# A change to a kernel

A Trainium2 kernel in raw Bass. Each change is traced through the code before it is run; then its result is given, and at the end why.

## The inputs

From the reference program:

~~~python
kernel_name = 'mk_adj_ffn_d4_adj_256_16a8cf'
~~~

The reference program's inputs, by name, type and shape:

~~~text
x: float32 [2708, 256]
adj: float32 [2708, 2708]
L0_gnn_W: float32 [256, 512]
L0_ffn_router_w: float32 [32, 256]
L0_ffn_router_b: float32 [32]
L0_ffn_W1: float32 [32, 256, 64]
L0_ffn_b1: float32 [32, 64]
L0_ffn_W2: float32 [32, 64, 256]
L0_ffn_b2: float32 [32, 256]
L1_gnn_W1: float32 [256, 256]
L1_gnn_b1: float32 [256]
L1_gnn_W2: float32 [256, 256]
L1_gnn_b2: float32 [256]
L1_gnn_W3: float32 [256, 256]
L1_gnn_b3: float32 [256]
L1_gnn_g1: float32 [256]
L1_gnn_be1: float32 [256]
L1_gnn_g2: float32 [256]
L1_gnn_be2: float32 [256]
L1_gnn_g3: float32 [256]
L1_gnn_be3: float32 [256]
L1_ffn_gate_w: float32 [256, 8]
L1_ffn_gate_b: float32 [8]
L1_ffn_W1: float32 [8, 256, 512]
L1_ffn_b1: float32 [8, 512]
L1_ffn_W2: float32 [8, 512, 256]
L1_ffn_b2: float32 [8, 256]
L2_gnn_W_proj: float32 [256, 256]
L2_gnn_b_proj: float32 [256]
L2_gnn_W_gcn: float32 [256, 256]
L2_gnn_b_gcn: float32 [256]
L2_ffn_Wg: float32 [256, 8]
L2_ffn_bg: float32 [8]
L2_ffn_bias: float32 [8]
L2_ffn_W1: float32 [8, 256, 512]
L2_ffn_b1: float32 [8, 512]
L2_ffn_W2: float32 [8, 512, 256]
L2_ffn_b2: float32 [8, 256]
L3_gnn_Wm: float32 [256, 256]
L3_gnn_al: float32 [64]
L3_gnn_ar: float32 [64]
L3_ffn_sW1: float32 [256, 256]
L3_ffn_sb1: float32 [256]
L3_ffn_sW2: float32 [256, 128]
L3_ffn_sb2: float32 [128]
L3_ffn_sW3: float32 [128, 256]
L3_ffn_sb3: float32 [256]
L3_ffn_eW1: float32 [4, 256, 128]
L3_ffn_eb1: float32 [4, 128]
L3_ffn_eW2: float32 [4, 128, 64]
L3_ffn_eb2: float32 [4, 64]
L3_ffn_eW3: float32 [4, 64, 256]
L3_ffn_eb3: float32 [4, 256]
L3_ffn_gW: float32 [256, 4]
L3_ffn_gb: float32 [4]
~~~

## The kernel

This version passes the check below. Parts that the changes do not touch are left out, as marked.

~~~python
from contextlib import ExitStack
import numpy as np
import concourse.bass as bass
from concourse import mybir
F32 = mybir.dt.float32
F16 = mybir.dt.float16
ALU = mybir.AluOpType
ACT = mybir.ActivationFunctionType
AX = mybir.AxisListType
N = 2708
D = 256
P = 128
KT = -(-N // P)
NP = KT * P
FT = D // P
CH = 6
CW = 452
NC = CH * CW
# ... lines 19 to 23 left out
HEADS, HF = 4, 64
THIRD = 2 * CW
# ... lines 26 to 31 left out
E1, H1 = 8, 512
# ... lines 33 to 54 left out
ST = 512
SLOT = KT * P
HS = D + 2
def build(nc, io):
    ctx = ExitStack()
    with ctx:
        def sb(name, shape, dt=F32):
            return ctx.enter_context(nc.sbuf_tensor(name, shape, dt))
        def sem(name):
# ... lines 64 to 66 left out
        XX = sb("XX", [P, KT * D])
        R2 = sb("R2", [P, KT * (HS + D) // 2])
        BIG = sb("BIG", [P, 7 * SLOT + 2048])
        YG = 7 * SLOT
        x = X1[:, :].rearrange("p (t d) -> p t d", t=KT)
        nrow = X2[:, :].rearrange("p (t d) -> p t d", t=KT)
        xT = X2[:, :].rearrange("p (f n) -> p f n", f=FT)
        XH = XX[:, 0:NP].bitcast(F16).rearrange("p (f n) -> p f n", f=FT)
        XL = XX[:, NP:2 * NP].bitcast(F16).rearrange("p (f n) -> p f n", f=FT)
# ... lines 76 to 79 left out
        def pslot(u):
            return BIG[:, u * SLOT:(u + 1) * SLOT].bitcast(F16).rearrange("p (h k c) -> p h k c", h=2, k=KT)
        def aslot(u):
            return BIG[:, u * SLOT:(u + 1) * SLOT].rearrange("p (k c) -> p k c", k=KT)
        wstage = BIG[:, YG:YG + 2048].rearrange("p (u n) -> p u n", u=4)
        yg1 = BIG[:, YG:YG + 1024].rearrange("p (u n) -> p u n", u=4)
        yg2 = BIG[:, YG:YG + 2048].rearrange("p (u a n) -> p u a n", u=4, a=2)
        gbe = BIG[:, YG:YG + 1536].rearrange("p (l w n) -> p l w n", l=3, w=2)
# ... lines 88 to 93 stand in the diff
        many = sb("many", [1, 1], I32)
        many_f = sb("many_f", [P, 4])
        cnt = sb("cnt", [P, KT])
# ... lines 97 to 105 left out
        b2h = sb("b2h", [P, 4, D], F16)
        b2l = sb("b2l", [P, 4, D], F16)
# ... lines 108 to 138 left out
        gm = sb("gm", [P, 2, HEADS])
# ... lines 140 to 144 left out
        xt = sb("xt", [P, 4, 4, P], F16)
        row = sb("row", [P, 3, 2 * D], F16)
        meanf = yln[:, 0, 0:P]
        ps = ctx.enter_context(nc.psum_tensor("ps", [P, 8, 512], F32))
        scratch = nc.dram_tensor("adj_split", (KT, P, 2, KT, P), F16).ap()
# ... lines 150 to 153 left out
        later = nc.dram_tensor("experts_split", (2, 2, P, 4 * E1 * H1), F16).ap()
# ... lines 155 to 166 left out
        def work(at, n, dt=F32):
# ... lines 168 to 172 left out
        hh = work(2560, 512, F16).rearrange("p (u t n) -> p u t n", u=2, t=4)
        hl = work(3072, 512, F16).rearrange("p (u t n) -> p u t n", u=2, t=4)
        yo = work(3584, 1024).rearrange("p (u n) -> p u n", u=4)
# ... lines 176 to 179 left out
        def dyn(start, size):
            return slice(start, start + size) if isinstance(start, int) else bass.DynSlice(start, size)
        sems, counts = {}, {}
        class Stage:
# ... lines 184 to 194 left out
            def at(self, n):
                return self.base[n]
            def end(self, n):
                return self[n], self.base[n] + self.totals[n]
            def wait(self, eng, n, count):
                if count > 0:
                    eng.wait_ge(self[n], self.base[n] + count)
        class Own:
            def __init__(self, name):
                self.sem, self.n = sem(name), 0
            def inc(self, op):
                op.then_inc(self.sem, 1)
                self.n += 1
                return self.n
        dv, ac, po = Own("dve_own"), Own("act_own"), Own("pool_own")
# ... lines 210 to 223 left out
        LC.done = [(LC["ld"], 16 * len(small)), (LC["v"], CONST_DVE)]
# ... lines 225 to 242 left out
        def const_dve(v):
            v.wait_ge(LC["ld"], 16 * len(small))
            v.wait_ge(LC["p"], 3)
            v.tensor_copy(rowh[:, :], rowsf[:, :]).then_inc(LC["v"], 1)
            v.tensor_copy(b2h[:, :, :].rearrange("p a b -> p (a b)"), b2f[:, :]).then_inc(LC["v"], 1)
# ... lines 248 to 253 left out
            v.tensor_tensor(rowl[:, :], rowsf[:, :], rowh[:, :], ALU.subtract).then_inc(LC["v"], 1)
            v.tensor_tensor(b2l[:, :, :].rearrange("p a b -> p (a b)"), b2f[:, :],
                            b2h[:, :, :].rearrange("p a b -> p (a b)"), ALU.subtract).then_inc(LC["v"], 1)
            v.tensor_scalar(padm[:, :], pos1[:, :], float(LAST), None, ALU.is_le).then_inc(LC["v"], 1)
            v.tensor_scalar(padbig[:, :], pos1[:, :], float(LAST), 16384.0, ALU.is_gt, ALU.mult).then_inc(LC["v"], 1)
            v.memset(cnt[:, :], 0.0).then_inc(LC["v"], 1)
            v.memset(dtmp[:, :, :], 0.0).then_inc(LC["v"], 1)
        WS = Stage("w", ld0=0, ld1=0, ld2=0, ld3=0, hi=0, lo=0)
        wblocks = [0]
        class Weights:
            def __init__(self, src, hi, lo, n, width):
                self.src, self.hi, self.lo, self.n, self.width = src, hi, lo, n, width
                self.base = wblocks[0]
                wblocks[0] += n
                self.done = [(WS["lo"], wblocks[0])]
            def at(self, b):
                return slice(b * self.width, (b + 1) * self.width)
            def sp(self, sp):
                for b in range(self.n):
                    m = self.base + b
                    if m >= 4:
                        sp.wait_ge(WS["lo"], m - 3)
                    sp.dma_start(wstage[:, m % 4, 0:self.width], self.src[:, self.at(b)]).then_inc(WS[f"ld{m % 4}"], 16)
            def act(self, act, first=0, last=None):
                for b in range(first, self.n if last is None else last):
                    m = self.base + b
                    act.wait_ge(WS[f"ld{m % 4}"], 16 * (m // 4) + 16)
                    act.activation(self.hi[:, self.at(b)], wstage[:, m % 4, 0:self.width], ACT.Copy).then_inc(WS["hi"], 1)
            def pool(self, pool):
                for b in range(self.n):
                    m = self.base + b
                    pool.wait_ge(WS["hi"], m + 1)
                    pool.tensor_tensor(self.lo[:, self.at(b)], wstage[:, m % 4, 0:self.width], self.hi[:, self.at(b)],
                                       ALU.subtract).then_inc(WS["lo"], 1)
        def fsplit(n):
            return BIG[:, 0:n // 2].bitcast(F16), BIG[:, n // 2:n].bitcast(F16)
        class FromMemory:
            def __init__(self, i, hi, lo, n):
                self.i, self.parts, self.n, self.done = i, (hi, lo), n, []
            def sp(self, sp, sem):
                for c in range(4):
                    at = slice(c * self.n // 4, (c + 1) * self.n // 4)
                    for h in range(2):
                        sp.dma_start(self.parts[h][:, at], later[self.i - 1, h, :, at]).then_inc(sem, 16)
            def act(self, act, first=0, last=None):
                pass
            def pool(self, pool):
                pass
# ... lines 302 to 320 stand in the diff
                    sp.dma_start(later[0, :, :, self.at(b)].rearrange("h p n -> p h n"), self.cut[:, b % 4, :, :])\
# ... lines 322 to 336 stand in the diff
        F = {0: Weights(io["f0"], *fsplit(NF[0]), NF[0] // ST, ST)}
        W[1] = Weights(io["w1"], WH, WLo, 4, WB)
        LATER = LaterWeights()
        for i in (1, 2):
            F[i] = FromMemory(i, *fsplit(NF[i]), NF[i])
            W[i + 1] = Weights(io[f"w{i + 1}"], WH, WLo, 4, WB)
        def stats(v, src, q):
            return dv.inc(v.bn_stats(bst[:, q, :], src))
        def aggregate(v, q):
            return v.bn_aggr(mvt[:, q, :], bst[:, q, :])
        def root_act(act, q, n, s):
            k = ac.inc(act.activation(nrt[:, 5, q:q + n], mvt[:, q:q + n, 1], ACT.Ln, bias=eps[:, 0:1]))
            act.wait_ge(ac.sem, k)
            act.activation(nrt[:, 0, q:q + n], nrt[:, 5, q:q + n], ACT.Exp, scale=-0.5).then_inc(s["le"], 1)
        def root_pool(pool, q, n, s):
            k = po.inc(pool.tensor_scalar(nrt[:, 5, q:q + n], mvt[:, q:q + n, 1], LN_EPS, None, ALU.add))
            pool.wait_ge(po.sem, k)
            pool.tensor_tensor(nrt[:, 0, q:q + n], nrt[:, 5, q:q + n], mhalf[:, 0:n], ALU.pow).then_inc(s["le"], 1)
        def newton(v, q, n, last=True):
            r = nrt[:, 0, q:q + n]
            k = dv.inc(v.scalar_tensor_tensor(nrt[:, 1, q:q + n], mvt[:, q:q + n, 1], LN_EPS, r, ALU.add, ALU.mult))
            v.wait_ge(dv.sem, k)
            k = dv.inc(v.scalar_tensor_tensor(nrt[:, 2, q:q + n], nrt[:, 1, q:q + n], -0.5, r, ALU.mult, ALU.mult))
            v.wait_ge(dv.sem, k)
            op = v.scalar_tensor_tensor(nrt[:, 3, q:q + n], nrt[:, 2, q:q + n], 1.5, r, ALU.add, ALU.mult)
            if not last:
                return op
            v.wait_ge(dv.sem, dv.inc(op))
            return v.scalar_tensor_tensor(nrt[:, 4, q:q + n], mvt[:, q:q + n, 0], -1.0, nrt[:, 3, q:q + n],
                                          ALU.mult, ALU.mult)
# ... lines 367 to 405 left out
        class S0:
            def __init__(self):
                self.st = Stage("seq", tx=PR, xe=PR, ag=PR, le=PR, rs=PR, y=PR, t=PR, xh=PR, xl=PR, mm=PR, xa=PR,
                                hh=PR, hl=PR)
# ... lines 410 to 482 left out
                        v.tensor_tensor(x[:, pair(j), :], x[:, pair(j), :], ps[:, b:b + 2, 0:D], ALU.add).then_inc(s["xa"], 1)
# ... lines 484 to 601 left out
        class C1:
            GR = -(-PR // 2)
# ... lines 604 to 724 left out
        class C2:
            SPREAD = [(c, h) for c in range(2) for h in range(HEADS)]
# ... lines 727 to 803 left out
                        act.activation(self.columns(xT, j), self.tile(j % 2), ACT.Copy).then_inc(s["xe"], 1)
                        s.wait(act, "t", j + 1)
                        act.activation(self.columns(XH, j), self.tile(2 + j % 2), ACT.Copy).then_inc(s["xh"], 1)
# ... lines 807 to 836 left out
        class Rows:
# ... lines 838 to 840 left out
            def totals():
                return dict(rs=KT, y=KT, rh=KT, rl=KT, xv=KT, lg=KT, **{f"sr{u}": 16 * len(range(u, KT, 3)) for u in range(3)})
# ... lines 843 to 861 left out
            def high(self, act, s, t, turned):
                s.wait(act, "rs", t + 1)
                act.activation(yln[:, t % 4, :], x[:, t, :], ACT.Identity, bias=nrt[:, 4, t % 4:t % 4 + 1],
                               scale=nrt[:, 3, t % 4:t % 4 + 1]).then_inc(s["y"], 1)
                if t >= 3:
                    s.wait(act, f"sr{t % 3}", 16 * (t // 3))
                    s.wait(act, "t", turned + t - 2)
                s.wait(act, "y", t + 1)
                act.activation(row[:, t % 3, 0:D], yln[:, t % 4, :], ACT.Copy).then_inc(s["rh"], 1)
            def low(self, v, s, t):
                s.wait(v, "rh", t + 1)
                v.tensor_tensor(row[:, t % 3, D:2 * D], yln[:, t % 4, :], row[:, t % 3, 0:D], ALU.subtract).then_inc(s["rl"], 1)
            def away(self, act, s, t, turned):
                s.wait(act, "t", turned + t + 1)
                s.wait(act, "lg", t - 3)
                act.activation(xt[:, t % 4, :, :].rearrange("p q c -> p (q c)"), ps[:, 2 + t % 2, 0:D].bitcast(F16), ACT.Copy)\
                   .then_inc(s["xv"], 1)
                act.dma_start(xrows[t * P:(t + 1) * P, :], row[:, t % 3, :]).then_inc(s[f"sr{t % 3}"], 16)
        def statistics(v, s, t, q):
            k = stats(v, x[:, t, :], q)
            v.wait_ge(dv.sem, k)
            aggregate(v, q).then_inc(s["ag"], 1)
# ... lines 884 to 887 left out
        class P0:
            def __init__(self, flow):
                self.rows = Rows(E0, 4 * D, ["router_b"])
                self.st = Stage("seq", **{f"d{4 + u}": 16 * len(range(u, KT, 3)) for u in range(3)},
                                **{f"w{u}": 16 * len(range(u, KT, 4)) for u in range(4)},
                                hi=KT, lo=KT, used=KT, ev=KT, ag=KT, le=KT, t=KT, zp=1, **Rows.totals())
# ... lines 894 to 898 left out
            def load(self, sp, t):
                s = self.st
                dst = aslot(4 + t % 3)
                cols = min(P, NC - t * P)
                src = io["adjT"].rearrange("(k p) i -> p k i", p=P)[:, :, t * P:t * P + cols]
                sp.dma_start(dst[:, :, 0:cols], src).then_inc(s[f"d{4 + t % 3}"], 16)
# ... lines 905 to 911 left out
            def pe(self, pe):
                s, rows = self.st, self.rows
# ... lines 914 to 930 left out
            def act(self, act):
                s, rows = self.st, self.rows
# ... lines 933 to 951 left out
            def dve(self, v):
                s, rows = self.st, self.rows
                def split(t):
                    s.wait(v, "hi", t + 1)
                    v.tensor_tensor(pslot(t % 4)[:, 1], aslot(4 + t % 3), pslot(t % 4)[:, 0], ALU.subtract).then_inc(s["lo"], 1)
# ... lines 957 to 970 left out
                for t in range(KT + 1):
# ... lines 972 to 974 left out
                    if t >= 1:
                        s.wait(v, "le", t)
                        newton(v, (t - 1) % 4, 1).then_inc(s["rs"], 1)
                    if t + 2 < KT:
                        split(t + 2)
                    if t >= 1:
                        rows.low(v, s, t - 1)
        class P1:
            def __init__(self, flow, free, kept):
                self.rows = Rows(E1, 6 * D, ["gate_b"])
# ... lines 985 to 991 stand in the diff
                self.freed = [self.st.end("used"), self.st.end("rl"), self.st.end("cb")]
                self.counted = [self.st.end("cb")]
# ... lines 994 to 1008 stand in the diff
            def pe(self, pe):
                s, rows, T3 = self.st, self.rows, 3 * KT
                def vectors():
                    s.wait(pe, "dg", 14)
                    for i in range(3):
# ... lines 1014 to 1016 left out
                        mm.then_inc(s["gm"], 1)
                    for q in range(2):
                        mm = pe.matmul(ps[:, 4, q * P:(q + 1) * P], onesf[:, :], diag[:, 12 + q, :], start=True, stop=True)
                    mm.then_inc(s["gm"], 1)
                def turn(m):
                    s.wait(pe, "ny", m + 1)
                    s.wait(pe, "xl", m - 1)
# ... lines 1024 to 1036 left out
                for n in range(T3):
# ... lines 1038 to 1042 left out
                    for k in range(KT):
                        if n == 0 and k % 2 == 0:
                            self.flow.st.wait(pe, "hl", k // 2 + 1)
                        if n == 0 and k == 21:
                            vectors()
                        m = n - 1
                        if 0 <= m < 2 * KT and k == 14:
                            turn(m)
                        if 0 <= m < 2 * KT and k == 19:
# ... lines 1052 to 1065 stand in the diff
                s, rows = self.st, self.rows
                def raw(m):
                    s.wait(act, "used", m + 1)
                    s.wait(act, "ev", m - 1)
                    act.activation(etmp[:, m % 2, :], ps[:, m % 2, 0:D], ACT.Relu, scale=dinv[:, m % KT:m % KT + 1])\
                       .then_inc(s["e1"], 1)
                def right(m):
                    t, h = m % KT, self.H[m // KT + 1][0]
                    s.wait(act, "mm", m + 1)
                    act.activation(h[:, t, 0:D], ps[:, 4 + m % 2, 0:D], ACT.Identity, scale=dinv[:, t:t + 1]).then_inc(s["hh"], 1)
                def turned(m):
                    s.wait(act, "t", m + 1)
                    s.wait(act, "mm", m - 3)
                    act.activation(xt[:, m % 4, 0:2, :], ps[:, 2 + m % 2, 0:D].rearrange("p (f c) -> p f c", f=FT), ACT.Copy)\
                       .then_inc(s["xh"], 1)
                for i in range(3):
                    s.wait(act, "gm", i + 1)
# ... lines 1083 to 1111 stand in the diff
                s, rows = self.st, self.rows
                names = [("g1", "be1"), ("g2", "be2"), ("g3", "be3")]
                q = 0
                for c in [n for two in names for n in two] + ["b_gcn"]:
                    for f in range(FT):
                        a = _COLS[c] + f
                        v.tensor_scalar(diag[:, q, :], ident[:, :], cols[:, a:a + 1], None, ALU.mult).then_inc(s["dg"], 1)
                        q += 1
                s.wait(v, "gb", 4)
                dv.inc(v.tensor_tensor(bgl[:, :], ps[0:1, 4, 0:D], bgh[:, :], ALU.subtract))
                def add(m):
                    t = m % KT
                    s.wait(v, "e1", m + 1)
                    v.tensor_tensor(nrow[:, t, :], nrow[:, t, :], etmp[:, m % 2, :], ALU.add).then_inc(s["ev"], 1)
                    s.wait(v, "ev", m + 1)
                def right(m):
                    t, (h, l) = m % KT, self.H[m // KT + 1]
                    s.wait(v, "hh", m + 1)
                    v.scalar_tensor_tensor(l[:, t, :], ps[:, 4 + m % 2, 0:D], dinv[:, t:t + 1], h[:, t, 0:D], ALU.mult, ALU.subtract)\
                     .then_inc(s["hl"], 1)
                def norm(m, q):
                    t, i = m % KT, m // KT
                    k = dv.inc(v.scalar_tensor_tensor(yln[:, t % 4, :], nrow[:, t, :], mvt[:, q, 0:1], gbe[:, i, 0, :],
                                                      ALU.subtract, ALU.mult))
                    v.wait_ge(dv.sem, k)
                    return v.scalar_tensor_tensor(nrow[:, t, :], yln[:, t % 4, :], nrt[:, 3, q:q + 1], gbe[:, i, 1, :],
                                                  ALU.mult, ALU.add)
                def count(c):
# ... lines 1140 to 1175 stand in the diff
                self.st = Stage("seq", **{f"d{4 + u}": 16 * len(range(u, KT, 3)) for u in range(3)}, r=KT, th=KT, zp=1,
                                hi=KT, lo=KT, used=KT, ev=KT, ag=KT, le=KT, t=KT, **Rows.totals())
                self.flow, self.free, self.top = flow, free, top
                self.done = [self.st.end(n) for n in ("sr0", "sr1", "sr2", "lg")]
                self.freed = [self.st.end("used")]
# ... lines 1181 to 1193 left out
            def pe(self, pe):
                s, rows = self.st, self.rows
# ... lines 1196 to 1221 left out
            def act(self, act):
                s, rows = self.st, self.rows
# ... lines 1224 to 1240 left out
            def dve(self, v):
                s, rows = self.st, self.rows
# ... lines 1243 to 1250 left out
                    v.tensor_tensor(pslot(t % 4)[:, 1], aslot(4 + t % 3), pslot(t % 4)[:, 0], ALU.subtract).then_inc(s["lo"], 1)
# ... lines 1252 to 1272 left out
        class Route:
# ... lines 1274 to 1285 left out
            def sp(self, sp):
                for s, v in self.prod.freed:
                    sp.wait_ge(s, v)
                if self.i:
# ... lines 1290 to 1296 stand in the diff
                F[self.i].pool(pool)
            def pe(self, pe):
                s, E = self.st, self.E
# ... lines 1300 to 1306 left out
                J = self.J
# ... lines 1308 to 1334 left out
            def dve(self, v):
                s, E, A, J = self.st, self.E, self.A, self.J
# ... lines 1337 to 1420 left out
                high, low = (hl16[:, i, 0:A * KT] for i in range(2))
# ... lines 1422 to 1455 left out
        class Degrees:
# ... lines 1457 to 1462 left out
            def dve(self, v):
# ... lines 1464 to 1467 left out
                v.wait_ge(dv.sem, dv.inc(v.tensor_tensor(dtmp[:, 0, :], degs[:, :], dinv[:, :], ALU.mult)))
                k = dv.inc(v.scalar_tensor_tensor(dtmp[:, 1, :], dtmp[:, 0, :], -0.5, dinv[:, :], ALU.mult, ALU.mult))
                v.wait_ge(dv.sem, k)
                v.scalar_tensor_tensor(dinv[:, :], dtmp[:, 1, :], 1.5, dinv[:, :], ALU.add, ALU.mult).then_inc(s["ok"], 1)
        class Many:
# ... lines 1473 to 1483 left out
                v.tensor_reduce(many_f[:, 0:1], cnt[:, :], AX.X, ALU.max).then_inc(s["mx"], 1)
            def answer(self, v):
                s = self.st
# ... lines 1487 to 1492 stand in the diff
                self.scattered = E != E0
                J = self.J
                self.st = Stage("seq", **{f"g{u}": 16 * len(range(u, J, 4)) for u in range(4)}, t3=J, xf=J, hm=J, ha=J, hi=J, lo=J,
                                ym=J, yo=J, **{self.out(u): 16 * len(range(u, J, 4)) for u in range(4)},
                                **(dict(rh=LATER.N, rl=LATER.N, **{f"{n}{u}": 4 * LATER.N for n in "dw" for u in range(4)})
                                   if i == 1 else {}))
                self.hid, self.b1, self.b2, self.func, self.route = hid, b1, i, func, route
                self.done = [self.st.end(self.out(u)) for u in range(4)]
# ... lines 1501 to 1505 left out
            def experts(self, eng, j):
                E = self.E
                v = eng.value_load(eid[0:1, j:j + 1], min_val=0, max_val=E ** 3 - 1)
                return v % E, (v // E) % E, v // E ** 2
# ... lines 1510 to 1540 left out
            def pool(self, pool, deg=None):
# ... lines 1542 to 1558 left out
                for j in range(self.J):
                    if j + 7 < self.J:
                        gather(j + 7)
                    if self.scattered:
                        s.wait(pool, "yo", j + 1)
                        pool.indirect_dma_start(ys_dram[:, :], bass.IndirectOffsetOnAxis(ap=idxs[:, j:j + 1], axis=0),
                                                yo[:, j % 4, :], None).then_inc(s[self.out(j % 4)], 16)
            def pe(self, pe):
                after(pe, self.route, F[self.i])
                s, E, HT = self.st, self.E, self.HT
# ... lines 1569 to 1580 left out
                                          xg[:, j % 4, i * P:(i + 1) * P], ident16[:, :])
                    mm.then_inc(s["t3"], 1)
                def hidden(j):
# ... lines 1584 to 1590 stand in the diff
                    for t in range(HT):
                        out = ps[:, 2 + u, t * P:(t + 1) * P]
                        for f in range(FT):
                            w = dyn(at[j] + t * P, P)
# ... lines 1595 to 1597 left out
                def result(j):
                    u = j % 2
                    s.wait(pe, "lo", j + 1)
                    s.wait(pe, "yo", j - 1)
# ... lines 1602 to 1611 stand in the diff
                turn(2)
                hidden(1)
                for j in range(J):
# ... lines 1615 to 1619 left out
            def act(self, act):
                after(act, self.route)
                s, E, HT, J, e = self.st, self.E, self.HT, self.J, {}
                def turned(j):
                    u = j % 2
                    s.wait(act, "t3", j + 1)
                    s.wait(act, "hm", j - 1)
                    act.activation(xf[:, u, :, :].rearrange("p i n -> p (i n)"), ps[:, u, 0:D].bitcast(F16), ACT.Copy)\
                       .then_inc(s["xf"], 1)
                def hidden(j):
# ... lines 1630 to 1640 left out
                    s.wait(act, "ym", j - 1)
                    act.activation(hh[:, u, 0:HT, :], hact[:, u, 0:HT, :], ACT.Copy).then_inc(s["hi"], 1)
# ... lines 1643 to 1645 left out
                turned(2)
                hidden(1)
                for j in range(J):
                    if j + 3 < J:
                        turned(j + 3)
                    if j + 2 < J:
                        hidden(j + 2)
# ... lines 1653 to 1659 stand in the diff
                    v.tensor_tensor(hl[:, u, 0:HT, :], hact[:, u, 0:HT, :], hh[:, u, 0:HT, :], ALU.subtract).then_inc(s["lo"], 1)
                def result(j):
# ... lines 1662 to 1667 stand in the diff
                    low(j)
                for j in range(J):
                    if j + 2 < J:
                        low(j + 2)
# ... lines 1672 to 1674 left out
                    if self.i == 1 and 0 <= j - 2 < LATER.N:
                        self.weights_low(v, j - 2)
        class TopRows:
# ... lines 1678 to 1682 left out
            A, F, S, E, O = (BIG[:, i * NP:(i + 1) * NP] for i in range(5))
# ... lines 1684 to 1714 left out
            def dve(self, v):
                s = self.st
                A, F, S, E, O = self.A, self.F, self.S, self.E, self.O
                cand, bit, trial, ge = (bits[:, i, :] for i in range(4))
                left, n = room[:, 0, :], room[:, 1, :]
                with self.branch(v), v.Fori(0, KT) as t:
                    at = t * (self.BITS * self.STEP + self.REST)
                    done = 0
# ... lines 1723 to 1852 left out
                    v.tensor_tensor(cwl[0:E, cs], ps[0:E, 2 + g % 2, 0:n], cwh[0:E, cs], ALU.subtract).then_inc(s["lo"], 1)
# ... lines 1854 to 1889 left out
                v.sem_inc(s["lo"], 2)
# ... lines 1891 to 1909 left out
                def low(c, u):
                    v.wait_ge(s["hi"], s.at("hi") + c + 1)
                    y = ln_d[:, u, :, :] if self.gamma is None else self.src[:, :, chunk(c)]
                    v.tensor_tensor(XL[:, :, chunk(c)], y, XH[:, :, chunk(c)], ALU.subtract).then_inc(s["lo"], 1)
# ... lines 1914 to 1939 left out
                def high(c, u):
                    act.wait_ge(s["y"], s.at("y") + c + 1)
                    y = ln_d[:, u, :, :]
                    if self.gamma is not None:
                        g0, b0 = self.gamma
                        y = self.src[:, :, chunk(c)]
                        for f in range(FT):
                            op = act.activation(self.src[:, f, chunk(c)], ln_d[:, u, f, :], ACT.Identity,
                                                scale=cols[:, g0 + f:g0 + f + 1], bias=cols[:, b0 + f:b0 + f + 1])
                        op.then_inc(s["g"], 1)
                        act.wait_ge(s["g"], s.at("g") + c + 1)
                    act.activation(XH[:, :, chunk(c)], y, ACT.Copy).then_inc(s["hi"], 1)
# ... lines 1952 to 1962 left out
        class GAT:
# ... lines 1964 to 2099 left out
                def turned():
                    for g in range(6):
                        n = min(4 * P, NP - 4 * P * g)
                        act.wait_ge(s["tr"], g + 1)
                        act.activation(self.QT[0:HEADS, 4 * P * g:4 * P * g + n], ps[0:HEADS, 6 + g % 2, 0:n], ACT.Copy)\
                           .then_inc(s["qt"], 1)
# ... lines 2106 to 2155 left out
            def dve(self, v):
# ... lines 2157 to 2163 left out
                both = ps[:, 6, 0:8 * KT].rearrange("p (t i h) -> p i t h", i=2, h=HEADS)
# ... lines 2165 to 2227 left out
        class FFN3:
# ... lines 2229 to 2233 left out
            hi = BIG[:, W3N + 9 * CW:W3N + 9 * CW + 9 * CW // 2].bitcast(F16).rearrange("p (t n) -> p t n", t=9)
# ... lines 2235 to 2243 left out
            def pe(self, pe):
# ... lines 2245 to 2247 left out
                with pe.Fori(0, CH) as c:
                    X = [(XH[:, f, chunk(c)], XL[:, f, chunk(c)]) for f in range(FT)]
                    H = [(self.hi[:, t, :], self.lo[:, t, :]) for t in range(9)]
# ... lines 2251 to 2301 left out
            def dve(self, v):
                after(v, *self.before)
                s = self.st
                with v.Fori(0, CH) as c:
                    for i in range(9):
# ... lines 2307 to 2312 left out
                        v.wait_ge(s["hi"], c * 9 + i + 1)
                        v.tensor_tensor(self.lo[:, i, :], src, self.hi[:, i, :], ALU.subtract).then_inc(s["lo"], 1)
# ... lines 2315 to 2317 left out
                        op = v.tensor_tensor(x, x, ps[:, 6 + f, 0:CW], ALU.add)
                    op.then_inc(s["ev"], 1)
        class LastWeights(Weights):
            def pool(self, pool):
                for b in range(self.n):
                    m = self.base + b
                    pool.wait_ge(WS[f"ld{m % 4}"], 16 * (m // 4) + 16)
                    pool.tensor_copy(self.hi[:, self.at(b)], wstage[:, m % 4, 0:self.width]).then_inc(WS["hi"], 1)
                    pool.wait_ge(WS["hi"], m + 1)
                    pool.tensor_tensor(self.lo[:, self.at(b)], wstage[:, m % 4, 0:self.width], self.hi[:, self.at(b)],
                                       ALU.subtract).then_inc(WS["lo"], 1)
        s0 = S0()
        p0 = P0(s0)
# ... lines 2331 to 2351 left out
        def _(sp):
# ... lines 2353 to 2375 left out
        def _(act):
# ... lines 2377 to 2396 left out
        def _(v):
# ... lines 2398 to 2419 left out
        def _(pool):
# ... lines 2421 to 2438 left out
        def _(pe):
# ... lines 2440 to 2464 left out
def layout(i):
# ... lines 2466 to 2481 left out
    for n, E, H in ((0, E0, H0), (1, E1, H1), (2, E1, H1)):
        w1 = i[f"L{n}_ffn_W1"].transpose(1, 0, 2).reshape(D, E * H)
        w2 = i[f"L{n}_ffn_W2"].reshape(E * H, D)
# ... lines 2485 to 2499 left out
        at = slice(e % 2 * H0, (e % 2 + 1) * H0)
# ... lines 2501 to 2505 left out
    b2 = np.zeros((P, 4, D), f32)
# ... lines 2507 to 2527 left out
    io = {k[3:]: nc.dram_tensor(k, v.shape, mybir.dt.from_np(v.dtype), kind="ExternalInput").ap()
          for k, v in arrays.items()}
# ... lines 2530 to 2534 left out
~~~

## The check

Each version is built for the chip and then run in the instruction-level simulator with its race detector on. The run must end, and the outputs must be finite and agree with the reference within bounds. A version can fail by a data race, a semaphore race, a deadlock, NaN or inf, wrong values, a read of memory that it has not written, or a refusal by the build. The simulator fills memory that was never written with NaN and refuses most reads of bytes that still belong to an earlier tile. The race detector takes semaphore waits and drains, with what follows from them, as order. Queue order serves between TensorE's matmuls and transposes, except in the row-tile case below; on another engine it does not order a compute instruction's write after an earlier compute instruction's read, whatever the distance. It also counts as data races, when nothing orders them, two engines on one PSUM bank and 32-partition quadrant, reads included; two matmuls from different row tiles of one tiling mode into one bank and quadrant; and two Pool instructions in which different Q7 cores both read or both write the same 16 partitions, the cores being counted from each operand's start partition. A wait on an engine's compute instruction covers its earlier compute instructions. Most reads of SBUF or PSUM bytes last written under another tensor's name are refused, padding included.

## Change 1, to the kernel above

~~~diff
--- before.py
+++ after.py
@@ -88,6 +88,7 @@
         etmp = BIG[:, YG + 1536:YG + 2048].rearrange("p (u n) -> p u n", u=2)
         gv = BIG[:, YG + 512:YG + 512 + 5 * KT * HEADS].rearrange("p (i n) -> p i n", i=5)
         selE = BIG[:, 16384:16384 + E0 * P // 2].bitcast(F16)
+        b2rows = BIG[:, 16384:16384 + E1 * D]
         rowsf = XX[0:1, 0:NROWS]
         b2f = XX[:, NROWS:NROWS + 4 * D]
         itmp = XX[:, NROWS + 4 * D:NROWS + 4 * D + 512].bitcast(I32)
@@ -302,19 +303,23 @@
         class LaterWeights:
             N = 4 * E1 * H1 // ST
             GROUPS = N // 2
-            raw = XX[:, 0:4 * ST].rearrange("p (u n) -> p u n", u=4)
-            cut = XX[:, 4 * ST:8 * ST].bitcast(F16).rearrange("p (u h n) -> p u h n", u=4, h=2)
+            LD = ("th", "nn", "fm", "tx", "xe", "xa")
+            raw = XX[:, 0:6 * ST].rearrange("p (u n) -> p u n", u=6)
+            cut = XX[:, 6 * ST:10 * ST].bitcast(F16).rearrange("p (u h n) -> p u h n", u=4, h=2)
             def __init__(self):
                 self.base = wblocks[0]
                 wblocks[0] += self.N
             @staticmethod
             def at(b):
                 return slice(b * ST, (b + 1) * ST)
-            def load(self, sp, g):
+            def totals(self):
+                return dict(**{n: 16 * len(range(u, self.N, 6)) for u, n in enumerate(self.LD)},
+                            **{f"w{u}": 4 * self.N for u in range(4)})
+            def load(self, sp, s, g):
                 for b in (2 * g, 2 * g + 1):
-                    m = self.base + b
-                    sp.wait_ge(WS["lo"], m - 3)
-                    sp.dma_start(self.raw[:, b % 4, :], io["f1"][:, self.at(b)]).then_inc(WS[f"ld{m % 4}"], 16)
+                    if b >= 6:
+                        sp.wait_ge(WS["lo"], self.base + b - 5)
+                    sp.dma_start(self.raw[:, b % 6, :], io["f1"][:, self.at(b)]).then_inc(s[self.LD[b % 6]], 16)
             def store(self, sp, s, g):
                 for b in (2 * g, 2 * g + 1):
                     sp.wait_ge(WS["lo"], self.base + b + 1)
@@ -322,15 +327,14 @@
                       .then_inc(s[f"w{b % 4}"], 16)
             def high(self, act, s, g):
                 for b in (2 * g, 2 * g + 1):
-                    m = self.base + b
-                    act.wait_ge(WS[f"ld{m % 4}"], 16 * (m // 4) + 16)
+                    s.wait(act, self.LD[b % 6], 16 * (b // 6) + 16)
                     s.wait(act, f"w{b % 4}", 16 * (b // 4))
-                    act.activation(self.cut[:, b % 4, 0, :], self.raw[:, b % 4, :], ACT.Copy).then_inc(WS["hi"], 1)
+                    act.activation(self.cut[:, b % 4, 0, :], self.raw[:, b % 6, :], ACT.Copy).then_inc(WS["hi"], 1)
             def low(self, pool):
                 for b in range(self.N):
                     m = self.base + b
                     pool.wait_ge(WS["hi"], m + 1)
-                    pool.tensor_tensor(self.cut[:, b % 4, 1, :], self.raw[:, b % 4, :], self.cut[:, b % 4, 0, :], ALU.subtract)\
+                    pool.tensor_tensor(self.cut[:, b % 4, 1, :], self.raw[:, b % 6, :], self.cut[:, b % 4, 0, :], ALU.subtract)\
                         .then_inc(WS["lo"], 1)
         NF = {0: 4 * E0 * H0, 1: 4 * E1 * H1, 2: 4 * E1 * H1}
         W = {0: Weights(io["w0"], WH, WLo, 4, WB)}
@@ -985,7 +989,7 @@
                 T3 = 3 * KT
                 self.st = Stage("seq", **{f"d{u}": 16 * T3 // 6 for u in range(6)}, d6=16 * KT, cb=KT,
                                 used=T3, e1=T3, ev=T3, ag=T3 + KT, le=T3 + KT, ny=2 * KT, xh=2 * KT, xl=2 * KT, mm=2 * KT,
-                                hh=2 * KT, hl=2 * KT, t=T3, **{f"w{u}": 4 * LATER.N for u in range(4)}, dg=14, gm=4, gb=4, **Rows.totals())
+                                hh=2 * KT, hl=2 * KT, t=T3, **LATER.totals(), dg=14, gm=4, gb=4, **Rows.totals())
                 self.flow, self.free, self.kept = flow, free, kept
                 self.H = [(HAh, HAl), (HBh, HBl), (HAh, HAl)]
                 self.done = [self.st.end(n) for n in ("sr0", "sr1", "sr2", "lg", "w0", "w1", "w2", "w3")]
@@ -994,15 +998,16 @@
             def sp(self, sp):
                 s = self.st
                 after(sp, self.free, self.kept)
-                for n in range(3 * KT):
+                for n in range(3 * KT + 2):
                     s.wait(sp, "used", n - 5)
-                    sp.dma_start(pslot(n % 6), scratch[n % KT]).then_inc(s[f"d{n % 6}"], 16)
                     g = n - 2 * KT - 5
-                    if 0 <= g - 1 < LATER.GROUPS:
-                        LATER.store(sp, s, g - 1)
+                    if 0 <= g - 3 < LATER.GROUPS:
+                        LATER.store(sp, s, g - 3)
+                    if n < 3 * KT:
+                        sp.dma_start(pslot(n % 6), scratch[n % KT]).then_inc(s[f"d{n % 6}"], 16)
                     if 0 <= g < LATER.GROUPS:
-                        LATER.load(sp, g)
-                    if n % 3 == 2:
+                        LATER.load(sp, s, g)
+                    if n % 3 == 2 and n < 3 * KT:
                         c = n // 3
                         s.wait(sp, "cb", c)
                         sp.dma_start(BIG[:, 6 * SLOT:7 * SLOT], io["adj"][c * P:(c + 1) * P, :]).then_inc(s["d6"], 16)
@@ -1052,14 +1057,14 @@
                             linear(m)
                         if p and t == 0 and k >= 19:
                             s.wait(pe, "hl", (p - 1) * KT + k + 1)
-                        m = n - 2 - 2 * KT
-                        if m >= 0 and k == 4:
+                        m = n - 3 - 2 * KT
+                        if m >= 0 and k == 6:
                             rows.turn(pe, s, m, 2 * KT)
-                        if m >= 0 and k == 13:
+                        if m >= 0 and k == 14:
                             rows.logits(pe, s, m)
                         mm = three(pe, out, pr, k, h, l, D, k == 0, k == KT - 1)
                     mm.then_inc(s["used"], 1)
-                for t in (KT - 2, KT - 1):
+                for t in range(KT - 3, KT):
                     rows.turn(pe, s, t, 2 * KT)
                     rows.logits(pe, s, t)
             def act(self, act):
@@ -1083,29 +1088,31 @@
                     act.activation(gbe[:, i, :, :].rearrange("p w n -> p (w n)"), ps[:, 5 + i, :], ACT.Copy).then_inc(s["gb"], 1)
                 s.wait(act, "gm", 4)
                 act.activation(bgh[:, :], ps[0:1, 4, 0:D], ACT.Copy).then_inc(s["gb"], 1)
-                for n in range(1, 3 * KT + 2):
+                for n in range(1, 2 * KT + 1):
                     m = n - 1
-                    if m < 3 * KT:
-                        raw(m)
-                    if m < 2 * KT:
-                        if m % KT:
-                            right(m - 1)
-                        s.wait(act, "ag", m + 1)
-                        root_act(act, m % 4, 1, s)
-                        turned(m)
-                        if m % KT == KT - 1:
-                            right(m)
-                        continue
-                    t = m - 2 * KT
-                    if t >= 1:
-                        rows.away(act, s, t - 1, 2 * KT)
+                    raw(m)
+                    if m % KT:
+                        right(m - 1)
+                    s.wait(act, "ag", m + 1)
+                    root_act(act, m % 4, 1, s)
+                    turned(m)
+                    if m % KT == KT - 1:
+                        right(m)
+                for t in range(KT + 2):
                     if t < KT:
-                        for i in range(2):
-                            s.wait(act, "ag", 2 * KT + 2 * t + i + 1)
-                            root_act(act, t % 4 + (4 if i == 0 else 0), 1, s)
-                        rows.high(act, s, t, 2 * KT)
-                    if 0 <= t - 1 < LATER.GROUPS:
-                        LATER.high(act, s, t - 1)
+                        raw(2 * KT + t)
+                    if 1 <= t <= KT:
+                        s.wait(act, "ag", 2 * KT + 2 * t)
+                        root_act(act, (t - 1) % 4, 1, s)
+                    if t < KT:
+                        s.wait(act, "ag", 2 * KT + 2 * t + 1)
+                        root_act(act, 4 + t % 4, 1, s)
+                    if 1 <= t <= KT:
+                        rows.high(act, s, t - 1, 2 * KT)
+                    if t >= 2:
+                        rows.away(act, s, t - 2, 2 * KT)
+                    if 0 <= t - 2 < LATER.GROUPS:
+                        LATER.high(act, s, t - 2)
             def pool(self, pool):
                 LATER.low(pool)
             def dve(self, v):
@@ -1140,36 +1147,45 @@
                     v.wait_ge(s["d6"], s.at("d6") + 16 * c + 16)
                     rows32 = BIG[:, 6 * SLOT:7 * SLOT]
                     v.tensor_scalar(rows32, rows32, 0.0, None, ALU.is_gt, ALU.add, accum_out=cnt[:, c:c + 1]).then_inc(s["cb"], 1)
-                for m in range(3 * KT):
+                for m in range(2 * KT):
                     t = m % KT
                     add(m)
-                    q = m % 4 if m < 2 * KT else 4 + t % 4
+                    q = m % 4
                     k = stats(v, nrow[:, t, :], q)
                     v.wait_ge(dv.sem, k)
                     aggregate(v, q).then_inc(s["ag"], 1)
-                    if m < 2 * KT and t:
+                    if t:
                         right(m - 1)
-                    s.wait(v, "le", m + 1 if m < 2 * KT else 2 * KT + 2 * t + 1)
+                    s.wait(v, "le", m + 1)
                     v.wait_ge(dv.sem, dv.inc(newton(v, q, 1, last=False)))
-                    op = norm(m, q)
-                    if m < 2 * KT:
-                        op.then_inc(s["ny"], 1)
-                        if m % 3 == 1:
-                            count(m // 3)
-                        s.wait(v, "xh", m + 1)
-                        v.tensor_tensor(xt[:, m % 4, 2:4, :], ps[:, 2 + m % 2, 0:D].rearrange("p (f c) -> p f c", f=FT),
-                                        xt[:, m % 4, 0:2, :], ALU.subtract).then_inc(s["xl"], 1)
-                        if t == KT - 1:
-                            right(m)
-                        continue
-                    v.wait_ge(dv.sem, dv.inc(op))
-                    v.wait_ge(dv.sem, dv.inc(v.tensor_tensor(x[:, t, :], x[:, t, :], nrow[:, t, :], ALU.add)))
-                    statistics(v, s, t, t % 4)
+                    norm(m, q).then_inc(s["ny"], 1)
                     if m % 3 == 1:
                         count(m // 3)
-                    s.wait(v, "le", 2 * KT + 2 * t + 2)
-                    newton(v, t % 4, 1).then_inc(s["rs"], 1)
-                    rows.low(v, s, t)
+                    s.wait(v, "xh", m + 1)
+                    v.tensor_tensor(xt[:, m % 4, 2:4, :], ps[:, 2 + m % 2, 0:D].rearrange("p (f c) -> p f c", f=FT),
+                                    xt[:, m % 4, 0:2, :], ALU.subtract).then_inc(s["xl"], 1)
+                    if t == KT - 1:
+                        right(m)
+                for t in range(KT + 1):
+                    m, q = 2 * KT + t, 4 + t % 4
+                    if t < KT:
+                        add(m)
+                        k = stats(v, nrow[:, t, :], q)
+                        v.wait_ge(dv.sem, k)
+                        aggregate(v, q).then_inc(s["ag"], 1)
+                    if t:
+                        s.wait(v, "le", 2 * KT + 2 * t)
+                        newton(v, (t - 1) % 4, 1).then_inc(s["rs"], 1)
+                    if t < KT:
+                        s.wait(v, "le", 2 * KT + 2 * t + 1)
+                        v.wait_ge(dv.sem, dv.inc(newton(v, q, 1, last=False)))
+                        v.wait_ge(dv.sem, dv.inc(norm(m, q)))
+                        v.wait_ge(dv.sem, dv.inc(v.tensor_tensor(x[:, t, :], x[:, t, :], nrow[:, t, :], ALU.add)))
+                        statistics(v, s, t, t % 4)
+                    if t:
+                        rows.low(v, s, t - 1)
+                    if t < KT and m % 3 == 1:
+                        count(m // 3)
         class P2:
             def __init__(self, flow, free, top):
                 self.rows = Rows(E1, 4 * D, ["bg", "bias"])
@@ -1290,7 +1306,11 @@
                     F[self.i].sp(sp, self.st["sel"])
                 else:
                     F[0].sp(sp)
-                sp.dma_start(selE, io["selE"]).then_inc(self.st["sel"], 16)
+                if self.A == 1:
+                    sp.dma_start(selE, io["selE"]).then_inc(self.st["sel"], 16)
+                else:
+                    b2 = io["b2"][0:self.E, self.i * D:(self.i + 1) * D].rearrange("(o e) d -> o e d", o=1)
+                    sp.dma_start(b2rows.rearrange("p (e d) -> p e d", d=D), b2.to_broadcast([P, self.E, D])).then_inc(self.st["sel"], 16)
                 after(sp, self.prod)
                 W[self.i + 1].sp(sp)
             def pool(self, pool):
@@ -1487,6 +1507,10 @@
                 s.wait(v, "ar", 1)
                 v.wait_ge(dv.sem, dv.inc(v.tensor_scalar(many_f[:, 2:3], many_f[:, 1:2], float(TOPK_ROWS), None, ALU.is_gt)))
                 v.tensor_copy(many[:, :], many_f[0:1, 2:3]).then_inc(s["ok"], 1)
+        def with_bias(v, s, e, out, both, done):
+            k = dv.inc(v.tensor_tensor(out, both[:, 0:D], b2rows[:, dyn(e * D, D)], ALU.add))
+            v.wait_ge(dv.sem, k)
+            v.tensor_tensor(out, out, both[:, D:2 * D], ALU.add).then_inc(s[done], 1)
         class Experts:
             def __init__(self, i, E, hid, b1, func, route):
                 self.i, self.J, self.E, self.HT = i, TILES[E], E, max(1, hid // E // P)
@@ -1584,7 +1608,8 @@
                     u = j % 2
                     if j % 2 == 0:
                         for i, z in enumerate(self.experts(pe, j)[0:2]):
-                            e[j + i] = pe.snap(z * P)
+                            if not self.scattered:
+                                e[j + i] = pe.snap(z * P)
                             at[j + i] = pe.snap(first(z) * P)
                     s.wait(pe, "xf", j + 1)
                     s.wait(pe, "ha", j - 1)
@@ -1602,10 +1627,13 @@
                     for t in range(HT):
                         w = W2[:, :, dyn(at[j] * 2 + t * D, D)]
                         pe.matmul(ps[:, 4 + u, :].rearrange("p (h d) -> p h d", h=2), hh[:, u, t, :], w, start=t == 0, stop=False)
-                        pe.matmul(ps[:, 4 + u, 0:D], hl[:, u, t, :], w[:, 0], start=False, stop=False)
-                    sel = selE[:, dyn(e[j], P)]
-                    pe.matmul(ps[:, 4 + u, 0:D], sel, b2h[:, self.b2, :], start=False, stop=False)
-                    pe.matmul(ps[:, 4 + u, 0:D], sel, b2l[:, self.b2, :], start=False, stop=True).then_inc(s["ym"], 1)
+                        mm = pe.matmul(ps[:, 4 + u, 0:D], hl[:, u, t, :], w[:, 0], start=False,
+                                       stop=self.scattered and t == HT - 1)
+                    if not self.scattered:
+                        sel = selE[:, dyn(e[j], P)]
+                        pe.matmul(ps[:, 4 + u, 0:D], sel, b2h[:, self.b2, :], start=False, stop=False)
+                        mm = pe.matmul(ps[:, 4 + u, 0:D], sel, b2l[:, self.b2, :], start=False, stop=True)
+                    mm.then_inc(s["ym"], 1)
                 turn(0)
                 turn(1)
                 hidden(0)
@@ -1653,7 +1681,7 @@
                     if self.i == 1 and 0 <= j - 2 < LATER.N:
                         self.weights_high(act, j - 2)
             def dve(self, v, between=None):
-                s, HT, J = self.st, self.HT, self.J
+                s, HT, J, e = self.st, self.HT, self.J, {}
                 def low(j):
                     u = j % 2
                     s.wait(v, "hi", j + 1)
@@ -1662,6 +1690,11 @@
                     s.wait(v, "ym", j + 1)
                     if j >= 4:
                         s.wait(v, self.out(j % 4), 16 * (j // 4))
+                    if self.scattered:
+                        if j % 2 == 0:
+                            e[j], e[j + 1], _ = self.experts(v, j)
+                        with_bias(v, s, e[j], yo[:, j % 4, :], ps[:, 4 + j % 2, :], "yo")
+                        return
                     v.tensor_reduce(yo[:, j % 4, :], ps[:, 4 + j % 2, :].rearrange("p (h d) -> p d h", h=2), AX.X, ALU.add)\
                      .then_inc(s["yo"], 1)
                 for j in range(2):
~~~

### Trace

1. Hunks in order.
 - `b2rows`: names BIG words 16384..18432 (E1*D = 2048).
 - `LaterWeights`: raw is 6 slots in XX 0..3072, cut 4 slots in XX 3072..5120. Load completions move from `WS["ld*"]` to six `seq` names.
 - P1 totals, sp, pe, act, dve: a software-pipelined last third.
 - `Route.sp`: loads selE or b2rows.
 - `with_bias`, Experts pe and dve: the second bias moves from two matmuls to VectorE.

2. XX sizes. KT = 22, so XX has 22·256 = 5632 words. raw ends at 3072, and cut at 3072 + 2048 = 5120. As F16, cut is 4·2·512 elements, as shaped. It fits.

3. LATER's load semaphores. N = 4·8·512/512 = 32, GROUPS = 16. Block b signals `LD[b % 6]`; ScalarE waits `16 * (b // 6) + 16`. Trips: b=0 waits 16 on "th"; b=6 waits 32 on "th"; b=31 waits 96 on "nn" (len(range(1,32,6)) = 6, total 96). Two loads of one name are never in flight together, because load b waits `self.base + b - 5` on lo, meaning block b-6 is finished, and that block's hi waited for its DMA. The new names are internally consistent. Whether other `seq` stages using "nn" and "fm" are ordered against them sits in left-out lines.

4. Removed increments, listed with their readers. The old `load` ended in `.then_inc(WS[f"ld{m % 4}"], 16)`, 32 times, 8 per name. The readers are LATER.high (now rewritten) and also every `Weights.act`: `act.wait_ge(WS[f"ld{m % 4}"], 16 * (m // 4) + 16)`, with `m = self.base + b`. Does a Weights object created after LATER still count LATER's blocks? The constructor keeps `self.base = wblocks[0]` and `wblocks[0] += self.N`. Then `LATER = LaterWeights()` precedes `W[i + 1] = Weights(...)` for i = 1, 2. So W[2].base includes the 32.

5. Numbers for that. Let B be LATER.base; W[2].base = B + 32. Blocks before B each added one increment to their own ld name. For W[2]'s block 0, m = B + 32, name ld{B%4}. The wait value is 16·((B+32)//4) + 16 = 16·(B//4) + 144. Increments that can arrive: one per earlier block of that residue, giving 16·(B//4), plus this block's own 16, total 16·(B//4) + 16. The shortfall is 8·16 = 128.

6. Could anything fill the gap? W[2] has n = 4 blocks, so it adds one increment per ld name. SP's fifth-and-later loads for W[3] first need `WS["lo"], m - 3`, which requires Pool's lo, which requires ScalarE's hi, which is the stuck wait. The second split in Experts 1 has its own "d" and "w" names, `**{f"{n}{u}": 4 * LATER.N for n in "dw" ...}`. FromMemory signals the "sel" semaphore. `WS = Stage("w", ld0=0, ...)` only declares. No changed line adds to `WS["ld*"]`. Every change is in the diff, so no left-out line can have been altered to compensate; the old code balanced through the 32 increments now gone.

7. hi and lo remain balanced: LATER.high still increments `WS["hi"]` and low increments `WS["lo"]` 32 times, matching the base. Only the ld side is out of step.

8. Is W[2] used? `Route.sp` issues `W[self.i + 1].sp(sp)`, so Route 1 loads W[2] and its hi conversions on ScalarE wait as in step 5. The act call site is left out, but W[2] is P2's weights and its `done` is `(WS["lo"], ...)`, which can only be reached through those hi increments.

9. P1, examined for an earlier failure. SP trips: n=49 gives g=0, loads blocks 0, 1; n=52 stores group 0; n=64 loads group 15; n=67 (last, 3·22+1) has g=18 and stores group 15. The store of group G comes at n = 52+G, waiting on ScalarE step t = G+2, which needs PE tile 46+G for `raw`, and `turn(G)` in PE tile 47+G for `away`. Both tiles' loads were issued already. No cycle here.

10. ag and le counts. DVE t=0 makes ag 45 then, after `le` 45, ag 46. ScalarE t=0 waits 45. At t=1 DVE makes ag 47, then waits le 46; ScalarE waits ag 46 and gives le 46, then waits ag 47 and gives le 47, which DVE wants as 2·22+2+1 = 47. At t=22 DVE waits le 88 and ScalarE waits ag 88. All match.

11. yln reuse: `norm` at t writes yln[t%4], last used by row t-4; `low(t-4)` waited "rh" for ScalarE's read, and DVE's own read is covered by later `dv.sem` waits. Closed.

12. Experts bias. `with_bias` takes one PSUM and one SBUF input in each op, within VectorE's limit of one PSUM tensor input as the Trainium skill's PSUM page has it. The second op rereads `out` after `v.wait_ge(dv.sem, k)`. e is at most 7, so the slice ends at 2048. The load of b2rows reaches DVE through PE's `after(pe, self.route, ...)`, then "ym". PE bank reuse waits "yo", now on the second add. That `A == 1` holds exactly when `E == E0` cannot be read from printed lines.

13. Weighing. No failure was found in P1's printed lines. The ld shortfall of 128 is independent of schedule: ScalarE stops on W[2]'s first block, Pool follows on hi, then every engine needing W[2] for P2. The expected result is a hang, with a `seq` name conflict or an A/E0 mismatch only as unprovable alternatives.

Verdict before the run: it deadlocks (chance of passing: 4 in 100).

### Result

The version failed with a data race.

~~~text
RaceCondition: Single-core race (core 0)
READ(experts_split) without proper synchronization with prior op WRITE(experts_split) that updates seq_w0 to 432, but this READ only waited on seq_w0 >= 416. Both are SDMA packets (numbered per (queue, engine) ring, over the whole run, in the order their producers registered them): prior is packets on HWDGE queue of SP (qSPDynamicHW) engines 0,1,2,3,4,5,6,7,8,9,10,11,12,13,14,15 (#284 on engine 0); current is packets on HWDGE queue of SP (qSPDynamicHW) engines 0,1,2,3,4,5,6,7,8,9,10,11,12,13,14,15 (#294 on engine 0): same ring (engine 0), but no packet from #284 up to (not including) #294 carr [cut]
Prior Instruction I-592 :  SP DMACopy wait:S[w_lo]>=53 out=[dt.float16@experts_split_set+14336:[[16384, 128], [2097152, 2], [1, 512]]] in=[dt.float16@XX_set+6144:[[11264, 128], [512, 2], [1, 512]]] queue=qSPDynamicHW mode=Copy oob_is_err=True cce_op=AluOpType.bypass single_packet=False ant_dge_precooked=True  update:S[seq_w0]+=16
Current Instruction I-609 :  SP DMACopy out=[dt.float16@BIG_set+12288:[[43520, 128], [1, 4096]]] in=[dt.float16@experts_split_set+12288:[[16384, 128], [1, 4096]]] queue=qSPDynamicHW mode=Copy oob_is_err=True cce_op=AluOpType.bypass single_packet=False ant_dge_precooked=True  update:S[route_sel]+=16
~~~

## Trying a fix

I-592 stores block 28 (14336/512), bringing `seq_w0` to its end, 432. I-609, `FromMemory.sp` under `Route.sp`, reads `later` knowing only 416; the message is cut at "carr". `P1.freed` names no w total. Before the change, the last adj load at n = 65 followed store group 15, so its strongly ordered `d6` count, through "cb", likely covered the stores. `store(sp, s, g - 3)` now issues groups 14 and 15 at n = 66 and 67, after that load. Waiting for all four totals covers the read; `freed` precedes it, `done` comes too late. Steps 4 to 6 found another fault, still ahead: `WS["ld*"]` lost 32 increments. `Weights.act` and `LastWeights.pool` must discount those blocks; `hi` and `lo` must keep counting them.

~~~diff
--- before.py
+++ after.py
@@ -261,5 +261,5 @@
             v.memset(dtmp[:, :, :], 0.0).then_inc(LC["v"], 1)
         WS = Stage("w", ld0=0, ld1=0, ld2=0, ld3=0, hi=0, lo=0)
-        wblocks = [0]
+        wblocks = [0, 0]
         class Weights:
             def __init__(self, src, hi, lo, n, width):
@@ -267,4 +267,5 @@
                 self.base = wblocks[0]
                 wblocks[0] += n
+                self.skip = wblocks[1]
                 self.done = [(WS["lo"], wblocks[0])]
             def at(self, b):
@@ -279,5 +280,5 @@
                 for b in range(first, self.n if last is None else last):
                     m = self.base + b
-                    act.wait_ge(WS[f"ld{m % 4}"], 16 * (m // 4) + 16)
+                    act.wait_ge(WS[f"ld{m % 4}"], 16 * ((m - self.skip) // 4) + 16)
                     act.activation(self.hi[:, self.at(b)], wstage[:, m % 4, 0:self.width], ACT.Copy).then_inc(WS["hi"], 1)
             def pool(self, pool):
@@ -310,4 +311,5 @@
                 self.base = wblocks[0]
                 wblocks[0] += self.N
+                wblocks[1] += self.N
             @staticmethod
             def at(b):
@@ -994,5 +996,5 @@
                 self.H = [(HAh, HAl), (HBh, HBl), (HAh, HAl)]
                 self.done = [self.st.end(n) for n in ("sr0", "sr1", "sr2", "lg", "w0", "w1", "w2", "w3")]
-                self.freed = [self.st.end("used"), self.st.end("rl"), self.st.end("cb")]
+                self.freed = [self.st.end(n) for n in ("used", "rl", "cb", "w0", "w1", "w2", "w3")]
                 self.counted = [self.st.end("cb")]
             def sp(self, sp):
@@ -2355,5 +2357,5 @@
                 for b in range(self.n):
                     m = self.base + b
-                    pool.wait_ge(WS[f"ld{m % 4}"], 16 * (m // 4) + 16)
+                    pool.wait_ge(WS[f"ld{m % 4}"], 16 * ((m - self.skip) // 4) + 16)
                     pool.tensor_copy(self.hi[:, self.at(b)], wstage[:, m % 4, 0:self.width]).then_inc(WS["hi"], 1)
                     pool.wait_ge(WS["hi"], m + 1)
~~~

SP now waits for all 32 stores before reading them back; those stores depend on nothing later, so no cycle arises. With B = 24, W[2]'s first block is 56 and waits for 112, which is six earlier loads plus its own. Slot numbers stay, since 32 is a multiple of 4. The risk lies in code not yet run: `b2rows` against the next owner of slots 5 and 6, the expert registers on VectorE, and left-out `ld` readers. Chance of passing: 72 in 100.

The patched version passed the check.

The pass confirms that no race or hang remains in the check with both repairs in; the `skip` repair was tested only together with the `freed` one, and the patched version was not run on a chip. It cures the race with completion waits. Even the first quarter's load waits for all stores, as it did through "cb" before the change. P2's `freed` names only "used", so cover for Experts 1's stores rests on left-out lines.

## Why change 1 failed

By the Trainium skill's DMA page, a semaphore increment lands after every earlier write of its SDMA engine, and only of that engine's earlier writes; the last `d6` load covers 128 partitions and so posts from all 16 engines, and its full count covered every store until groups 14 and 15 moved behind it. On a chip harm is possible: the page says one queue does not order a read after a write, so stale weights could load. The second rule: an absolute count may include only blocks that post to that semaphore.

The trace in hindsight. Step 9 computed "n=67 ... stores group 15" but checked only for deadlock, never who reads `later`. Step 6 dismissed `FromMemory` as signalling "sel", and step 8 quoted `W[self.i + 1].sp(sp)` while passing over the F load above it. Setting `freed` beside `n % 3 == 2 and n < 3 * KT` would have shown that no wait covers the last stores. Step 13's "No failure was found" therefore missed the earlier fault, and its expected hang and the verdict were wrong for this run.

Step 4's list of readers was incomplete: `LastWeights.pool` also waits on `WS[f"ld{m % 4}"]`, and the patched version changes that line too.

The shortfall of steps 4 to 6 stands by arithmetic: with base 24, `W[2]` starts at 56 and waited for 240, against 112 available. Its hang was not run, since Route 1 issues the F loads before the `W[2]` loads.

To carry over. When a change moves DMA stores, or the transfers that follow them, look for the reader of the stored bytes and name the completion wait that covers every store it reads. A later transfer on the same rings may have been giving that order unannounced.
